# Reordering of DMA issue and tensor-engine work in the routing, attention-output and feed-forward phases

A Trainium2 kernel in raw Bass, reviewed for correctness before it was run.

## The reference

~~~python
import numpy as np
import jax
import jax.numpy as jnp
def _softmax(x, axis=-1):
    return jax.nn.softmax(x, axis=axis)
def _gelu(x):
    return jax.nn.gelu(x, approximate=True)
def _silu(x):
    return jax.nn.silu(x)
def _sigmoid(x):
    return jax.nn.sigmoid(x)
def _layernorm(x, axis=-1, eps=1e-05):
    m = jnp.mean(x, axis=axis, keepdims=True)
    v = jnp.var(x, axis=axis, keepdims=True)
    return (x - m) / jnp.sqrt(v + eps)
def _scatter_add(tgt, idx, src, axis=0):
    return tgt.at[idx].add(src)
def _segment_sum(src, seg, n):
    return jax.ops.segment_sum(src, seg, n)
kernel_name = 'mk_seq_postln_d2_jaxref_r8_d08b66'
def setup_inputs(seed: int=0):
    np.random.seed(seed)
    _w = jnp.asarray
    def _L0_attn_setup():
        import jax, jax.numpy as jnp
        import numpy as np
        EPS = 1e-15
        HEAD_DIM = 32
        PAD_VAL = 1.0
        key = jax.random.key(seed)
        k1, k2, k3, k4 = jax.random.split(key, 4)
        B, N, C = (2, 512, 256)
        s = 1.0 / np.sqrt(C).astype(np.float32)
        x = jax.random.normal(k1, (B, N, C), jnp.float32)
        w_qkv = jax.random.normal(k2, (3 * C, C), jnp.float32) * s
        w_proj = jax.random.normal(k3, (C, C), jnp.float32) * s
        b_proj = jax.random.normal(k4, (C,), jnp.float32) * 0.01
        return {'x': x, 'w_qkv': w_qkv, 'w_proj': w_proj, 'b_proj': b_proj}
    _L0_attn_in = _L0_attn_setup()
    def _L0_ffn_setup():
        import jax, jax.numpy as jnp
        import numpy as np
        TOP_K = 4
        NUM_EXPERTS = 16
        key = jax.random.key(seed)
        ks = jax.random.split(key, 6)
        B, S, H, I, E = (2, 128, 256, 224, NUM_EXPERTS)
        return {'x': jax.random.normal(ks[0], (B, S, H), dtype=jnp.float32), 'router_w': jax.random.normal(ks[1], (E, H), dtype=jnp.float32) * 0.02, 'expert_bias': jnp.zeros((E,), dtype=jnp.float32), 'gate_proj': jax.random.normal(ks[2], (E, H, I), dtype=jnp.float32) * 0.02, 'up_proj': jax.random.normal(ks[3], (E, H, I), dtype=jnp.float32) * 0.02, 'down_proj': jax.random.normal(ks[4], (E, I, H), dtype=jnp.float32) * 0.02}
    _L0_ffn_in = _L0_ffn_setup()
    def _L1_attn_setup():
        import jax, jax.numpy as jnp
        import numpy as np
        B, S, E, H = (2, 256, 256, 16)
        NOPE, ROPE, VD = (128, 64, 128)
        QH = NOPE + ROPE
        LORA = 64
        ROPE_THETA = 10000.0
        EPS = 1e-06
        def _rope(xp, cos, sin):
            d2 = xp.shape[-1] // 2
            x1, x2 = (xp[..., :d2], xp[..., d2:])
            return jnp.concatenate([x1 * cos - x2 * sin, x2 * cos + x1 * sin], axis=-1)
        key = jax.random.key(seed)
        ks = jax.random.split(key, 5)
        sd = lambda n: 1.0 / np.sqrt(n)
        return {'x': jax.random.normal(ks[0], (B, S, E), jnp.float32), 'wq': jax.random.normal(ks[1], (E, H * QH), jnp.float32) * sd(E), 'wkv_a': jax.random.normal(ks[2], (E, LORA + ROPE), jnp.float32) * sd(E), 'wkv_b': jax.random.normal(ks[3], (LORA, H * (NOPE + VD)), jnp.float32) * sd(LORA), 'wo': jax.random.normal(ks[4], (H * VD, E), jnp.float32) * sd(H * VD), 'kv_norm_scale': jnp.ones((LORA,), jnp.float32)}
    _L1_attn_in = _L1_attn_setup()
    def _L1_ffn_setup():
        import jax, jax.numpy as jnp
        import numpy as np
        DIM = 256
        HID = 704
        ZERO_POINT = 128.0
        def _qlinear(x, wq, scale):
            W = (wq.astype(jnp.float32) - ZERO_POINT) * scale[:, None]
            return jnp.einsum('bsd,hd->bsh', x, W)
        key = jax.random.key(seed)
        ks = jax.random.split(key, 7)
        B, S = (4, 256)
        sg = jax.random.uniform(ks[1], (HID,)) * (0.02 / np.sqrt(DIM)) + 0.0001
        su = jax.random.uniform(ks[3], (HID,)) * (0.02 / np.sqrt(DIM)) + 0.0001
        sd = jax.random.uniform(ks[5], (DIM,)) * (0.02 / np.sqrt(HID)) + 0.0001
        return {'x': jax.random.normal(ks[0], (B, S, DIM), dtype=jnp.float32), 'wq_gate': jax.random.randint(ks[2], (HID, DIM), 0, 32, dtype=jnp.int32), 's_gate': sg, 'wq_up': jax.random.randint(ks[4], (HID, DIM), 0, 32, dtype=jnp.int32), 's_up': su, 'wq_down': jax.random.randint(ks[6], (DIM, HID), 0, 32, dtype=jnp.int32), 's_down': sd}
    _L1_ffn_in = _L1_ffn_setup()
    _d = {'L0_attn_x': _L0_attn_in['x'], 'L0_attn_w_qkv': _L0_attn_in['w_qkv'], 'L0_attn_w_proj': _L0_attn_in['w_proj'], 'L0_attn_b_proj': _L0_attn_in['b_proj'], 'L0_ffn_router_w': _L0_ffn_in['router_w'], 'L0_ffn_expert_bias': _L0_ffn_in['expert_bias'], 'L0_ffn_gate_proj': _L0_ffn_in['gate_proj'], 'L0_ffn_up_proj': _L0_ffn_in['up_proj'], 'L0_ffn_down_proj': _L0_ffn_in['down_proj'], 'L1_attn_wq': _L1_attn_in['wq'], 'L1_attn_wkv_a': _L1_attn_in['wkv_a'], 'L1_attn_wkv_b': _L1_attn_in['wkv_b'], 'L1_attn_wo': _L1_attn_in['wo'], 'L1_attn_kv_norm_scale': _L1_attn_in['kv_norm_scale'], 'L1_ffn_wq_gate': _L1_ffn_in['wq_gate'], 'L1_ffn_s_gate': _L1_ffn_in['s_gate'], 'L1_ffn_wq_up': _L1_ffn_in['wq_up'], 'L1_ffn_s_up': _L1_ffn_in['s_up'], 'L1_ffn_wq_down': _L1_ffn_in['wq_down'], 'L1_ffn_s_down': _L1_ffn_in['s_down']}
    _x0 = _d['L0_attn_x']
    _d['L0_attn_x'] = jax.random.normal(jax.random.fold_in(jax.random.key(seed), 1), (2, 1024, 256), dtype=_x0.dtype)
    del _x0
    return _d
def reference(L0_attn_x, L0_attn_w_qkv, L0_attn_w_proj, L0_attn_b_proj, L0_ffn_router_w, L0_ffn_expert_bias, L0_ffn_gate_proj, L0_ffn_up_proj, L0_ffn_down_proj, L1_attn_wq, L1_attn_wkv_a, L1_attn_wkv_b, L1_attn_wo, L1_attn_kv_norm_scale, L1_ffn_wq_gate, L1_ffn_s_gate, L1_ffn_wq_up, L1_ffn_s_up, L1_ffn_wq_down, L1_ffn_s_down):
    def _L0_attn_ref(x, w_qkv, w_proj, b_proj):
        import jax, jax.numpy as jnp
        import numpy as np
        EPS = 1e-15
        HEAD_DIM = 32
        PAD_VAL = 1.0
        B, N, C = x.shape
        d = HEAD_DIM
        h = C // d
        qkv = (x @ w_qkv.T).reshape(B, N, 3, C)
        q, k, v = (qkv[:, :, 0], qkv[:, :, 1], qkv[:, :, 2])
        def to_heads(t):
            return t.reshape(B, N, h, d).transpose(0, 2, 3, 1)
        q = jax.nn.relu(to_heads(q))
        k = jax.nn.relu(to_heads(k))
        v = to_heads(v)
        v_pad = jnp.pad(v, ((0, 0), (0, 0), (0, 1), (0, 0)), constant_values=PAD_VAL)
        vk = jnp.einsum('bhen,bhdn->bhed', v_pad, k)
        out = jnp.einsum('bhed,bhdn->bhen', vk, q)
        out = out[:, :, :-1] / (out[:, :, -1:] + EPS)
        out = out.reshape(B, C, N).transpose(0, 2, 1)
        return out @ w_proj.T + b_proj
    def _L0_ffn_ref(x, router_w, expert_bias, gate_proj, up_proj, down_proj):
        import jax, jax.numpy as jnp
        import numpy as np
        TOP_K = 4
        NUM_EXPERTS = 16
        logits = jnp.einsum('bsh,eh->bse', x, router_w) + expert_bias
        scores = jax.nn.softmax(logits, axis=-1)
        top_w, top_idx = jax.lax.top_k(scores, TOP_K)
        top_w = top_w / jnp.sum(top_w, axis=-1, keepdims=True)
        g = jnp.einsum('bsh,khe->bske', x, gate_proj)
        u = jnp.einsum('bsh,khe->bske', x, up_proj)
        act = jax.nn.silu(g) * u
        out = jnp.einsum('bske,keh->bskh', act, down_proj)
        sel = jnp.take_along_axis(out, top_idx[..., None], axis=2)
        return jnp.sum(sel * top_w[..., None], axis=2)
    def _L1_attn_ref(x, wq, wkv_a, wkv_b, wo, kv_norm_scale):
        import jax, jax.numpy as jnp
        import numpy as np
        B, S, E, H = (2, 256, 256, 16)
        NOPE, ROPE, VD = (128, 64, 128)
        QH = NOPE + ROPE
        LORA = 64
        ROPE_THETA = 10000.0
        EPS = 1e-06
        def _rope(xp, cos, sin):
            d2 = xp.shape[-1] // 2
            x1, x2 = (xp[..., :d2], xp[..., d2:])
            return jnp.concatenate([x1 * cos - x2 * sin, x2 * cos + x1 * sin], axis=-1)
        b, s, _ = x.shape
        q = (x @ wq).reshape(b, s, H, QH).transpose(0, 2, 1, 3)
        q_nope, q_pe = (q[..., :NOPE], q[..., NOPE:])
        kva = x @ wkv_a
        ckv, k_pe = (kva[..., :LORA], kva[..., LORA:])
        ckv = ckv * jax.lax.rsqrt(jnp.mean(ckv * ckv, axis=-1, keepdims=True) + EPS)
        ckv = ckv * kv_norm_scale
        kv = (ckv @ wkv_b).reshape(b, s, H, NOPE + VD).transpose(0, 2, 1, 3)
        k_nope, v = (kv[..., :NOPE], kv[..., NOPE:])
        pos = jnp.arange(s, dtype=jnp.float32)
        inv = 1.0 / ROPE_THETA ** (jnp.arange(0, ROPE, 2, dtype=jnp.float32) / ROPE)
        ang = pos[:, None] * inv
        cos, sin = (jnp.cos(ang), jnp.sin(ang))
        q_pe = _rope(q_pe, cos, sin)
        k_pe = _rope(k_pe[:, None, :, :], cos, sin)
        qs = jnp.concatenate([q_nope, q_pe], axis=-1)
        ks_ = jnp.concatenate([k_nope, jnp.broadcast_to(k_pe, (b, H, s, ROPE))], axis=-1)
        scale = QH ** (-0.5)
        scores = jnp.einsum('bhqd,bhkd->bhqk', qs, ks_) * scale
        causal = jnp.tril(jnp.ones((s, s), dtype=bool))
        scores = jnp.where(causal, scores, jnp.finfo(scores.dtype).min)
        attn = jax.nn.softmax(scores, axis=-1)
        out = jnp.einsum('bhqk,bhkd->bhqd', attn, v)
        out = out.transpose(0, 2, 1, 3).reshape(b, s, H * VD)
        return out @ wo
    def _L1_ffn_ref(x, wq_gate, s_gate, wq_up, s_up, wq_down, s_down):
        import jax, jax.numpy as jnp
        import numpy as np
        DIM = 256
        HID = 704
        ZERO_POINT = 128.0
        def _qlinear(x, wq, scale):
            W = (wq.astype(jnp.float32) - ZERO_POINT) * scale[:, None]
            return jnp.einsum('bsd,hd->bsh', x, W)
        gate = _qlinear(x, wq_gate, s_gate)
        gate = jax.nn.silu(gate)
        up = _qlinear(x, wq_up, s_up)
        return _qlinear(gate * up, wq_down, s_down)
    x = L0_attn_x
    x = _layernorm(x + _L0_attn_ref(x, L0_attn_w_qkv, L0_attn_w_proj, L0_attn_b_proj), axis=-1)
    x = _layernorm(x + _L0_ffn_ref(x, L0_ffn_router_w, L0_ffn_expert_bias, L0_ffn_gate_proj, L0_ffn_up_proj, L0_ffn_down_proj), axis=-1)
    x = _layernorm(x + _L1_attn_ref(x, L1_attn_wq, L1_attn_wkv_a, L1_attn_wkv_b, L1_attn_wo, L1_attn_kv_norm_scale), axis=-1)
    x = _layernorm(x + _L1_ffn_ref(x, L1_ffn_wq_gate, L1_ffn_s_gate, L1_ffn_wq_up, L1_ffn_s_up, L1_ffn_wq_down, L1_ffn_s_down), axis=-1)
    return x
_drawn_inputs = setup_inputs
def setup_inputs(seed=0):
    import zlib
    import numpy as np
    out = dict(_drawn_inputs(seed))
    spreads = {'L0_ffn_expert_bias': (0.0, 0.8), 'L1_attn_kv_norm_scale': (1.0, 0.2)}
    factors = {'L0_attn_b_proj': 4.906,
     'L0_ffn_router_w': 8.0,
     'L0_ffn_gate_proj': 7.002,
     'L0_ffn_up_proj': 6.913,
     'L0_ffn_down_proj': 6.912,
     'L1_ffn_s_gate': 8.0,
     'L1_ffn_s_up': 8.0,
     'L1_ffn_s_down': 8.0}
    for name, (base, spread) in spreads.items():
        noise = np.random.default_rng([zlib.crc32(name.encode()), seed]).standard_normal(out[name].shape)
        drawn = base * np.exp(spread * noise) if base else spread * noise
        out[name] = jnp.asarray(drawn.astype(out[name].dtype))
    for name, factor in factors.items():
        out[name] = (out[name] * factor).astype(out[name].dtype)
    return out
~~~

## The kernel before

This version passed the check below.

Parts that the change does not touch are left out, as marked.

~~~python
from contextlib import ExitStack
import numpy as np
import concourse.bass as bass
from concourse import mybir
F32 = mybir.dt.float32
F32R = mybir.dt.float32r
BF16 = mybir.dt.bfloat16
I32 = mybir.dt.int32
U32 = mybir.dt.uint32
ALU = mybir.AluOpType
ACT = mybir.ActivationFunctionType
AX_X = mybir.AxisListType.X
P = 128
B, S, C = 2, 1024, 256
T = B * S
NT = T // P
KC = C // P
WIDE = 512
NCH = T // WIDE
EPS_LN = 1e-5
EPS_DEN = 1e-15
HD = 32
E, TOPK, I = 16, 4, 224
IH = I // 2
SLOT_TILES = T * TOPK // P + E - 1
WIDTH_HOT = 86
ROW = C + E
FAR = 2048
H, NOPE, ROPE, VD, LORA = 16, 128, 64, 128, 64
QH = NOPE + ROPE
SCALE = QH ** -0.5
EPS_RMS = 1e-6
QT = S // P
PAIRS = H // 2
MASKED = -1e30
HID = 704
ZERO_POINT = 128.0
HT = [(n * P, min(P, HID - n * P)) for n in range((HID + P - 1) // P)]
# ... lines 39 to 75 left out
class Memory:
# ... lines 77 to 85 left out
    def sb(self, name, shape, dt=F32):
        return self.stack.enter_context(self.nc.sbuf_tensor(f"{self.name}_{name}", shape, dt))
    def ps(self, name, shape, dt=F32):
        return self.stack.enter_context(self.nc.psum_tensor(f"{self.name}_{name}", shape, dt))
    def sem(self, name):
        self.sems.append(self.nc.alloc_semaphore(f"{self.name}_{name}"))
# ... lines 92 to 100 left out
def phase_linear_attention(nc, bank, cst_tile, table_in, cst, bf, x_tok, xT, z, x_in, xT_in, wqkvT_in, wprojT_in,
                           bproj_in, w_gu, weights_loaded, logit_ps, gate_in, up_in, zero, sums, power, x_rows, router_w,
                           router_b, router_loaded, routerT_in, bias_in, zeroed, rows_stored):
    LATE = 5
    PASSES = ((0, 0), (1, 0), (0, 1))
    PER = P // HD
    NUM = P + PER
    with Memory(nc, "lin") as m:
# ... lines 109 to 128 left out
        W_PARTS = (slice(C, 3 * C), slice(0, C))
        CT = WIDE // P
# ... lines 131 to 140 left out
        with nc.Block() as block:
            @block.sync
            def _(sp):
# ... lines 144 to 157 left out
                for e in range(E):
                    for a, src in enumerate((gate_in, up_in)):
                        sp.dma_start(gu[:, e, :, a * I:(a + 1) * I], src[e].rearrange("(k p) n -> p k n", p=P)
                                     ).then_inc(weights_loaded, 16)
                for g in range(NCH):
                    sp.wait_ge(norm.x_sb, (g + 1) * NT // NCH)
# ... lines 164 to 398 left out
def phase_route(nc, bank, cst, xT, logit_ps, bias, router_loaded, slot_row, slot_far, tile_is, tile_expert, wqk, wo,
                wqk_rows, vo, wqk_stored, wqT_in, wq_in, wkvbT_in, wo_in, w_down, weights_loaded, down_in, x_rows, rows_stored):
    N = NT * E
    ST = SLOT_TILES
    with Memory(nc, "route") as m:
# ... lines 404 to 433 left out
        is_lo = m.sb("is_lo", [P, 4, TOPK, P], F32R)
        HOT = 8
        is_hi = m.sb("is_hi", [P, HOT, WIDTH_HOT], F32R)
        token1 = m.sb("token1", [P, NT])
        empty = m.sb("empty", [P, ST])
        far = m.sb("far", [P, 1])
        slot_f = m.sb("slot_f", [P, ST])
        spare = m.sb("spare", [P, ST])
        token1_i = m.sb("token1_i", [P, NT], I32)
        ends = m.sb("ends", [P, ST, E + 1])
        n_ends = m.sb("n_ends", [1, ST])
        HG = 2
        wqT = m.sb("wqT", [P, 2, HG, C])
        wvT = xT[:, 0, :].rearrange("p (h x) -> p h x", h=H)
        wkT = xT[:, 1, 0:H * LORA].rearrange("p (h x) -> p h x", h=H)
        rope_loaded, wk_loaded, kv_loaded, zero_sb = (m.sem(n) for n in ("rope_loaded", "wk_loaded", "kv_loaded", "zero_sb"))
        wq_loaded = [m.sem(f"wq_loaded{s}") for s in range(2)]
        a_mm, a_sb, vo_mm, vo_sb, vo_lo_sb = (m.sem(n) for n in ("a_mm", "a_sb", "vo_mm", "vo_sb", "vo_lo_sb"))
        place_sb, dve_sb, count_mm, hot_sb, lo_sb, slot_mm = (
            m.sem(n) for n in ("place_sb", "dve_sb", "count_mm", "hot_sb", "lo_sb", "slot_mm"))
        expo_sb, shifted_sb, chosen_sb, spread_sb, lo4_sb, weight_sb = (
            m.sem(n) for n in ("expo_sb", "shifted_sb", "chosen_sb", "spread_sb", "lo4_sb", "weight_sb"))
        KEYS_AT = {8 + 9 * i: 2 + i for i in range(6)}
        VALUES_AT = {12 + 9 * i: 2 + i for i in range(6)}
        VALUES_LOW_AT = {19 + 9 * i: 2 + i for i in range(5)}
        rank_ps = bank[:, 1, 0:N]
        tally_ps = bank[:, 2, 0:N]
        slot_ps = bank[:, 3, 0:WIDTH_HOT]
        by_e = lambda a: a.rearrange("p (t e) -> p t e", e=E)
        over_e = lambda a: a.unsqueeze(2).to_broadcast([P, NT, E])
        with nc.Block() as block:
            @block.sync
            def _(sp):
                kvT = wkvbT_in.rearrange("(h x) l -> x h l", x=NOPE + VD)
                nopeT = wqT_in.rearrange("(h x) c -> x h c", x=QH)
                for g in range(2):
                    sp.dma_start(wqT[:, g], nopeT[0:NOPE, g * HG:(g + 1) * HG]).then_inc(wq_loaded[g], 16)
                sp.dma_start(wkT, kvT[0:NOPE]).then_inc(wk_loaded, 16)
                sp.wait_ge(zero_sb, 1)
                for odd in range(2):
                    sp.dma_start(wvT.rearrange("p (n two) x -> p two n x", two=2)[:, odd, :, odd * LORA:(odd + 1) * LORA],
                                 kvT.rearrange("x (n two) l -> x two n l", two=2)[NOPE:NOPE + VD, odd]).then_inc(kv_loaded, 16)
                sp.dma_start(wo[:], wo_in.rearrange("(h v) c -> v h c", v=VD)).then_inc(kv_loaded, 16)
                for k in range(KC):
                    sp.dma_start(wqk[:, k].rearrange("p (h x) -> p h x", h=H)[:, :, LORA:2 * LORA],
                                 wq_in[k * P:(k + 1) * P, :].rearrange("p (h x) -> p h x", h=H)[:, :, NOPE:QH]
                                 ).then_inc(rope_loaded, 16)
                sp.dma_start(w_down[:].rearrange("p (e k n) -> p e k n", e=E, k=2),
                             down_in.rearrange("e (k p) n -> p e k n", p=IH)).then_inc(weights_loaded, 16)
                for g in range(2, H // HG):
                    sp.wait_ge(a_mm, g - 1)
                    sp.dma_start(wqT[:, g % 2], nopeT[0:NOPE, g * HG:(g + 1) * HG]).then_inc(wq_loaded[g % 2], 16)
                sp.wait_ge(rope_loaded, 16 * KC)
                sp.wait_ge(a_sb, H // HG)
                for k in range(KC):
                    sp.dma_start(wqk_rows.rearrange("n p k x -> p k n x")[:, k],
                                 wqk[:, k].rearrange("p (n x) -> p n x", x=2 * P)).then_inc(wqk_stored, 16)
            @block.tensor
            def _(pe):
                def fold_keys(g):
                    if g == 1:
                        pe.wait_ge(shifted_sb, 1)
                    pe.wait_ge(wk_loaded, 16)
                    pe.wait_ge(wq_loaded[g % 2], 16 * (g // 2 + 1))
                    if g >= 2:
                        pe.wait_ge(a_sb, g - 1)
                    for k in range(KC):
                        for i in range(HG):
                            mm = nc.tensor.matmul(bank[:, 4 + g % 2, (k * HG + i) * LORA:(k * HG + i + 1) * LORA],
                                                  wqT[:, g % 2, i, k * P:(k + 1) * P], wkT[:, g * HG + i, :],
                                                  start=True, stop=True)
                    mm.then_inc(a_mm, 1)
                def fold_values(n):
                    pe.wait_ge(kv_loaded, 16 * 3)
                    if n >= 2:
                        pe.wait_ge(vo_lo_sb, n - 1)
                    for odd in range(2):
                        mm = nc.tensor.matmul(bank[:, 6 + n % 2, 0:C], wvT[:, 2 * n + odd, :], wo[:, 2 * n + odd, :],
                                              start=odd == 0, stop=odd == 1)
                    mm.then_inc(vo_mm, 1)
                pe.wait_ge(chosen_sb, 1)
                flat = chosen[:].rearrange("p t e -> p (t e)")
                nc.tensor.matmul(rank_ps, cst["before"], flat, start=True, stop=True)
                nc.tensor.matmul(tally_ps, ones[:, 0:P], flat, start=True, stop=True).then_inc(count_mm, 1)
                for g in range(2):
                    fold_keys(g)
                    fold_values(g)
                for n in range(NT * TOPK):
                    t, k = divmod(n, TOPK)
                    if t % 2:
                        pe.wait_ge(lo4_sb, t // 2 + 1)
                    else:
                        pe.wait_ge(lo_sb, t // 2 * TOPK + k + 1)
                    pe.wait_ge(hot_sb, n + 1)
                    nc.tensor.matmul(slot_ps, is_lo[:, t % 4, k, :], is_hi[:, n % HOT],
                                     start=n == 0, stop=n == NT * TOPK - 1).then_inc(slot_mm, 1)
                    if n in KEYS_AT:
                        fold_keys(KEYS_AT[n])
                    if n in VALUES_AT:
                        fold_values(VALUES_AT[n])
            @block.scalar
            def _(act):
                act.wait_ge(shifted_sb, 1)
                nc.scalar.activation(expo[:], shifted[:], ACT.Exp).then_inc(expo_sb, 1)
                act.wait_ge(weight_sb, 1)
                act.dma_start(x_rows[:, C:ROW].rearrange("(t p) e -> p t e", p=P), weight[:]).then_inc(rows_stored, 16)
                for g in range(H // HG):
                    act.wait_ge(a_mm, g + 1)
                    for k in range(KC):
                        ins = nc.scalar.copy(
                            wqk[:, k].rearrange("p (h x) -> p h x", h=H)[:, g * HG:(g + 1) * HG, 0:LORA],
                            bank[:, 4 + g % 2, k * HG * LORA:(k + 1) * HG * LORA].rearrange("p (h x) -> p h x", h=HG))
                    ins.then_inc(a_sb, 1)
                    act.wait_ge(vo_mm, g + 1)
                    nc.scalar.copy(vo[:, 0, g, :], bank[:, 6 + g % 2, 0:C]).then_inc(vo_sb, 1)
            @block.gpsimd
            def _(pool):
                nc.gpsimd.memset(wvT, 0.0).then_inc(zero_sb, 1)
                token = Count(spread_sb, pool)
                token.up(nc.gpsimd.iota(token1_i[:], pattern=[[P, NT]], base=1, channel_multiplier=1))
                token.settle()
                token.up(nc.gpsimd.tensor_copy(token1[:], token1_i[:]))
                pool.wait_ge(place_sb, 1)
                for t in range(0, NT, 2):
                    if t >= 4:
                        pool.wait_ge(slot_mm, (t - 3) * TOPK)
                    for k in range(TOPK):
                        n = t * TOPK + k
                        nc.gpsimd.tensor_scalar(is_lo[:, t % 4, k, :], cst["iota"], lo[:, n:n + 1], None,
                                                ALU.is_equal).then_inc(lo_sb, 1)
            @block.vector
            def _(dve):
                step = Count(dve_sb, dve)
                v = nc.vector
                step.up(v.memset(ones[:], 1.0))
                step.up(v.memset(ties_so_far[:, 0:1], 0.0))
                step.up(v.memset(earlier[:, 0, :], 0.0))
                dve.wait_ge(router_loaded, 32)
                step.up(v.tensor_tensor(logit[:], logit_ps, bias[:].unsqueeze(1).to_broadcast([P, NT, E]), ALU.add))
                step.settle()
                for t in range(NT):
                    step.up(v.max(top[:, t, :], logit[:, t, :]))
                step.settle()
                v.tensor_tensor(shifted[:], logit[:], over_e(top[:, :, 0]), ALU.subtract).then_inc(shifted_sb, 1)
                fourth = over_e(top[:, :, TOPK - 1])
                step.up(v.tensor_tensor(above[:], logit[:], fourth, ALU.is_gt))
                step.up(v.tensor_tensor(tie[:], logit[:], fourth, ALU.is_equal))
                step.settle()
                step.up(v.tensor_reduce(n_above[:], above[:], AX_X, ALU.add))
                step.up(v.tensor_tensor_scan(ties_so_far[:, 1:1 + N], ones[:], tie[:].rearrange("p t e -> p (t e)"), 0.0,
# ... lines 584 to 679 left out
def phase_experts(nc, bank, cst, w_gu, w_down, weights_loaded, weights_need, zeroed, rows_stored, x_rows, sums,
                  slot_row, slot_far, tile_is, tile_expert):
    AHEAD = 3
    with Memory(nc, "moe") as m:
# ... lines 684 to 688 left out
        hid = m.sb("hid", [P, 2, I])
        hidT = m.sb("hidT", [IH, 2, 2, P])
        y = m.sb("y", [P, 2, C])
        names = ("xT_mm", "xT_sb", "gu_mm", "gate_sb", "hid_sb", "hidT_mm", "hidT_sb", "y_mm", "y_sb")
# ... lines 693 to 697 left out
        gu_ps = [bank[:, 2 + s, 0:2 * I] for s in range(2)]
        hidT_ps = [bank[0:IH, 4 + s, 0:2 * P] for s in range(2)]
        y_ps = [bank[:, 6 + s, 0:C] for s in range(2)]
        ST = SLOT_TILES
        FIRST = 4
        ROUND = 12
        LAST = FIRST + (ST - FIRST) // ROUND * ROUND
# ... lines 705 to 719 left out
        with nc.Block() as block:
# ... lines 721 to 753 left out
            def _(pe):
# ... lines 755 to 773 left out
                def turn_hid(u, r):
# ... lines 775 to 777 left out
                    for k in range(2):
                        mm = nc.tensor.transpose(hidT_ps[s][:, k * P:(k + 1) * P], hid[:, s, k * IH:(k + 1) * IH],
                                                 cst["ident"])
                    mm.then_inc(hidT_mm, 1)
                def down(u, r, e):
# ... lines 783 to 785 left out
                    for k in range(2):
                        mm = nc.tensor.matmul(y_ps[s], hidT[:, s, k, :], w_down[:, bass.ds(e * 2 * C + k * C, C)],
                                              start=k == 0, stop=k == 1)
                    mm.then_inc(y_mm, 1)
                expert = {}
                def step(u, r):
# ... lines 792 to 803 left out
                    if r >= 1:
                        down(u, r - 1, expert[r - 1])
                pe.wait_ge(weights_loaded, weights_need)
                turn_x(0, 0)
                expert[0] = expert_of(0, 0)
# ... lines 809 to 869 left out
class Latent:
    GT = 4
    G = QT // GT
# ... lines 873 to 907 left out
    def input_rest(self, engine, k):
        engine.wait_ge(self.x_sb, 1)
        engine.tensor_tensor(self.x_hl[:, 1, k], self.x_own[:, k], self.x_hl[:, 0, k].bitcast(F32), ALU.subtract)
    def project(self, pe, tiles=range(QT)):
        pe.wait_ge(self.loaded, 32)
        for t in tiles:
# ... lines 914 to 984 left out
def phase_collect(nc, bank, cst, power, sums, z, x_tok, xT, x_hl, latent_of, cst_turned, turned_in, turned_loaded):
    with Memory(nc, "collect") as m:
        odd = m.sb("odd", [P, NT, C])
        GT = 4
        G = NT // GT
        OWN = S // WIDE
# ... lines 991 to 997 left out
        with nc.Block() as block:
# ... lines 999 to 1065 left out
            def _(pe):
# ... lines 1067 to 1082 left out
                pe.wait_ge(xT_sb, KC)
                latent.project(pe, range(GT))
                turn(1)
                pe.wait_ge(xT_sb, OWN * KC)
                latent.project(pe, range(GT, QT))
                turn(2)
                latent.turn(pe)
# ... lines 1090 to 1118 left out
def phase_attention(nc, name, bank, cst_turned, turned_loaded, bf, xT, x_hl, wqk_rows, w_raw, w_hl, k_hl, v_hl, oT, last_den):
    NB, BW = 4, 2 * P
    AHEAD = 2
    CHUNKS = S // WIDE
    QC = 2 * CHUNKS
    cos, sin = cst_turned[:, 0], cst_turned[:, 1]
    groups = [(i, jj) for i in range(NB) for jj in range(i + 1)]
    NG = len(groups)
    first_of = [groups.index((i, 0)) for i in range(NB)]
    last_of = [groups.index((i, i)) for i in range(NB)]
    STEPS = PAIRS * NG
# ... lines 1130 to 1136 left out
    NP = len(pieces)
    block_needs = [1 + max(y for y in range(NP) if pieces[y][0] // 2 == i) for i in range(NB)]
    NEXT_PIECES = [0, 0, 1, 2, 3, 3, 3, 3, 3, 3]
    OWN_PIECES = [2, 1] + [0] * (NG - 2)
    FIRST_PIECES = [3, 3, 2] + [0] * (NG - 3)
    EARLY = NP - sum(FIRST_PIECES)
    SPREAD_AT = {4: [(1, 0)], 5: [(1, 1)], 8: [(1, 2)], 1: [(0, 3)]}
    INVERT_AT = {1: (-1, 0), 2: (-1, 1), 3: (0, 0), 4: (0, 1), 5: (1, 0), 6: (1, 1), 7: (2, 0), 8: (2, 1)}
    PRODUCT_AT = {3: -1, 5: 0, 7: 1, 9: 2}
# ... lines 1146 to 1467 left out
                    for item in aside(n, x):
                        beside(item)
                    if x in INVERT_AT:
                        i, half = INVERT_AT[x]
                        if n * NB + i >= 0:
                            invert(n * NB + i, half)
def phase_output(nc, name, bank, cst, power, x_tok, oT, last_den, vo, b, latent_of=None, x_hl=None, quantised=None):
    with Memory(nc, name) as m:
        z = x_tok
        norm = LayerNorm(nc, m, z, x_tok, power, b * QT, QT, 2)
        y_mm, z_sb, x_mm, hi_sb, lo_sb = (m.sem(n) for n in ("y_mm", "z_sb", "x_mm", "hi_sb", "lo_sb"))
        GT = 4
        units = [(g, k) for g in range(NT // GT) for k in range(KC)] if x_hl is not None else []
        early = len(units) // B
        x_ps = [bank[:, 4 + n, :] for n in range(4)]
        latent = latent_of(m, b + 1) if latent_of else None
        y_ps = [bank[:, n, 0:C] for n in range(4)]
        o_hl = m.sb("o_hl", [P, 2, 2, PAIRS, P], F32R)
        o_hi_sb, o_lo_sb = m.sem("o_hi_sb"), m.sem("o_lo_sb")
        rden = m.sb("rden", [P, 2, P])
        rden_sb, divided = m.sem("rden_sb"), m.sem("divided")
        LATE = 2
        PASSES = ((0, 0), (0, 1), (1, 0))
        with nc.Block() as block:
            @block.sync
            def _(sp):
                if latent:
                    latent.load(sp)
                if quantised:
                    quantised.load(sp)
            @block.tensor
            def _(pe):
                def turn(n):
                    g, k = units[n]
                    if n >= 4:
                        pe.wait_ge(lo_sb, n - 3)
                    for i in range(GT):
                        t = g * GT + i
                        if t >= QT:
                            pe.wait_ge(norm.x_sb, t - QT + 1)
                        mm = nc.tensor.transpose(x_ps[n % 4][:, i * P:(i + 1) * P], x_tok[:, t, k * P:(k + 1) * P],
                                                 cst["ident"])
                    mm.then_inc(x_mm, 1)
                if latent:
                    latent.project(pe)
                for n in range(early):
                    turn(n)
                for t in range(QT):
                    if latent and t == 3:
                        latent.turn(pe)
                    if t >= 4:
                        pe.wait_ge(z_sb, t - 3)
                    pe.wait_ge(o_hi_sb, t + 1)
                    for i, (os, vs) in enumerate(PASSES):
                        if os:
                            pe.wait_ge(o_lo_sb, t + 1)
                        for n in range(PAIRS):
                            mm = nc.tensor.matmul(y_ps[t % 4], o_hl[:, t % 2, os, n, :], vo[:, vs, n, :],
                                                  start=i == 0 and n == 0, stop=i == len(PASSES) - 1 and n == PAIRS - 1)
                    mm.then_inc(y_mm, 1)
                for n in range(early, len(units)):
                    turn(n)
            @block.scalar
            def _(act):
                def o_high(t):
                    if t >= 2:
                        act.wait_ge(y_mm, t - 1)
                    if t >= QT - LATE:
                        act.wait_ge(divided, t - QT + LATE + 1)
                    nc.scalar.copy(o_hl[:, t % 2, 0], oT[:, :, t * P:(t + 1) * P]).then_inc(o_hi_sb, 1)
                def high(n):
                    g, k = units[n]
                    act.wait_ge(x_mm, n + 1)
                    nc.scalar.copy(x_hl[:, 0, k, g * WIDE:(g + 1) * WIDE], x_ps[n % 4]).then_inc(hi_sb, 1)
                for t in range(2):
                    o_high(t)
                for n in range(early):
                    high(n)
                if latent:
                    latent.highs(act)
                for t in range(2, QT):
                    o_high(t)
                    if latent and t == 3:
                        latent.key_highs(act)
                for n in range(early, len(units)):
                    high(n)
            @block.gpsimd
            def _(pool):
                def o_low(t):
                    pool.wait_ge(o_hi_sb, t + 1)
                    nc.gpsimd.tensor_tensor(o_hl[:, t % 2, 1], oT[:, :, t * P:(t + 1) * P], o_hl[:, t % 2, 0].bitcast(F32),
                                            ALU.subtract).then_inc(o_lo_sb, 1)
                if latent:
                    latent.make_ones(pool)
                for t in range(2):
                    o_low(t)
                if latent:
                    latent.rms(pool)
                for t in range(2, QT):
                    o_low(t)
                    if t % 2:
                        norm.deviations(pool, (t - 3) // 2)
                norm.deviations(pool, norm.groups - 1)
            @block.vector
            def _(dve):
                def low(n):
                    g, k = units[n]
                    dve.wait_ge(hi_sb, n + 1)
                    at = slice(g * WIDE, (g + 1) * WIDE)
                    nc.vector.tensor_tensor(x_hl[:, 1, k, at], x_ps[n % 4], x_hl[:, 0, k, at].bitcast(F32),
                                            ALU.subtract).then_inc(lo_sb, 1)
                for n in range(LATE):
                    own = oT[:, PAIRS - 1, S - (LATE - n) * P:S - (LATE - n - 1) * P]
                    nc.vector.reciprocal(rden[:, n % 2, :], last_den[:, n * P:(n + 1) * P]).then_inc(rden_sb, 1)
                    dve.wait_ge(rden_sb, n + 1)
                    nc.vector.tensor_tensor(own, own, rden[:, n % 2, :], ALU.mult).then_inc(divided, 1)
                if latent:
                    latent.begin(dve)
                    for g in range(latent.G):
                        latent.copy_raw(dve, g)
                    latent.finish_rows(dve)
                for n in range(early):
                    low(n)
                for t in range(QT):
                    if latent and t == 4:
                        latent.key_rest(dve)
                    if latent and t == 2:
                        latent.weights(dve)
                    if latent and t in (5, 6):
                        latent.input_rest(dve, t - 5)
                    dve.wait_ge(y_mm, t + 1)
                    nc.vector.tensor_tensor(z[:, b * QT + t, :], y_ps[t % 4], x_tok[:, b * QT + t, :],
                                            ALU.add).then_inc(z_sb, 1)
                    if quantised and t == 3:
                        quantised.shift(nc, dve)
                    if t % 2:
                        dve.wait_ge(z_sb, t + 1)
                        norm.statistics(dve, t // 2)
                        if t >= 2:
                            norm.normalise(dve, t // 2 - 1)
                norm.normalise(dve, QT // 2 - 1)
                for n in range(early, len(units)):
                    low(n)
class QuantisedWeights:
    def __init__(self, m, xT, gateT_in, upT_in, downT_in, s_gate_in, s_up_in, s_down_in):
        self.scale_ins = s_gate_in, s_up_in, s_down_in
        self.ins = gateT_in, upT_in, downT_in
        self.gate_up = xT.rearrange("p k t -> p (k t)")[:, 0:2 * KC * HID].rearrange("p (a k n) -> p a k n", a=2, k=KC
                                                                                     ).bitcast(I32)
        self.down = m.sb("raw_down", [P, len(HT), C], I32)
        self.w = m.sb("w", [P, 2, KC, HID], F32R)
        self.w_down = m.sb("w_down", [P, len(HT), C], F32R)
        self.s_gate = m.sb("s_gate", [P, len(HT)])
        self.s_up = m.sb("s_up", [P, len(HT)])
        self.s_down = m.sb("s_down", [P, C])
        self.loaded, self.w_sb, self.scales = m.sem("raw_loaded"), m.sem("w_sb"), m.sem("scales")
    def shift(self, nc, dve):
        dve.wait_ge(self.loaded, 16 * 6)
        whole = HID // P
        rest = HT[whole][1]
        for dst, src in ((self.w[:, 0], self.gate_up[:, 0]), (self.w[:, 1], self.gate_up[:, 1]),
                         (self.w_down[:, 0:whole, :], self.down[:, 0:whole, :]),
                         (self.w_down[0:rest, whole, :], self.down[0:rest, whole, :])):
            nc.vector.tensor_scalar(dst, src, -ZERO_POINT, None, ALU.add).then_inc(self.w_sb, 1)
    def load(self, sp):
        gateT_in, upT_in, downT_in = self.ins
        whole = HID // P * P
        for a, src in enumerate((gateT_in, upT_in)):
# ... lines 1636 to 1644 left out
        sp.dma_start(self.s_down[:], s_down_in.partition_broadcast(P)).then_inc(self.scales, 16)
def phase_feed_forward(nc, bank, x_hl, x_tok, power, quantised, out):
    NHT = len(HT)
    with Memory(nc, "ffn") as m:
        w, down = quantised.w, quantised.w_down
        s_gate, s_up, s_down, scales = quantised.s_gate, quantised.s_up, quantised.s_down, quantised.scales
        gate = m.sb("gated", [P, 2, WIDE])
        hid = m.sb("hid", [P, 2, WIDE])
        hid_hl = m.sb("hid_hl", [P, 2, 2, NHT, WIDE], F32R)
        scaled = m.sb("scaled", [P, 2, C])
        z = x_tok
        norm = LayerNorm(nc, m, z, x_tok, power, 0, NT, 2)
        stored = m.sem("stored")
        pad_sb = m.sem("pad_sb")
        gu_mm, gate_sb, hid_sb, hi_sb, lo_sb, y_mm, scaled_sb, z_sb = (
            m.sem(n) for n in ("gu_mm", "gate_sb", "hid_sb", "hi_sb", "lo_sb", "y_mm", "scaled_sb", "z_sb"))
        CT = WIDE // P
        FIRST_DOWN = 2
        norm_at = {ch * NHT + FIRST_DOWN + 2 * (i + 1): (ch - 1) * CT // 2 + i for ch in range(1, NCH) for i in range(CT // 2)}
        with nc.Block() as block:
            @block.sync
            def _(sp):
                for g in range(norm.groups):
                    sp.wait_ge(norm.x_sb, 2 * (g + 1))
                    at = slice(2 * g, 2 * (g + 1))
                    sp.dma_start(out.rearrange("(t p) c -> p t c", p=P)[:, at, :], x_tok[:, at, :]).then_inc(stored, 16)
                sp.wait_ge(stored, 16 * norm.groups)
            @block.tensor
            def _(pe):
                def gate_up(ch, n):
                    h0, hw = HT[n]
                    x = ch * NHT + n
                    if x >= 2:
                        pe.wait_ge(hid_sb, x - 1)
                    for a in range(2):
                        for i in range(2 * KC):
                            part, k = divmod(i, KC)
                            mm = nc.tensor.matmul(bank[0:hw, 2 * (x % 2) + a, :], w[:, a, k, h0:h0 + hw],
                                                  x_hl[:, part, k, ch * WIDE:(ch + 1) * WIDE],
                                                  start=i == 0, stop=i == 2 * KC - 1)
                    mm.then_inc(gu_mm, 1)
                def down_of(t):
                    ch, i = divmod(t, CT)
                    if t >= 4:
                        pe.wait_ge(z_sb, t - 3)
                    for part in range(2):
                        for n, (h0, hw) in enumerate(HT):
                            if t % CT == 0:
                                pe.wait_ge(lo_sb if part else hi_sb, ch * NHT + n + 1)
                            mm = nc.tensor.matmul(bank[:, 4 + t % 4, 0:C], hid_hl[:, part, ch % 2, n, i * P:(i + 1) * P],
                                                  down[:, n, :], start=part == 0 and n == 0,
                                                  stop=part == 1 and n == NHT - 1)
                    mm.then_inc(y_mm, 1)
                pe.wait_ge(quantised.w_sb, 4)
                pe.wait_ge(pad_sb, 2)
                for ch in range(NCH):
                    for n in range(NHT):
                        gate_up(ch, n)
                        if ch and 0 <= n - FIRST_DOWN < CT:
                            down_of((ch - 1) * CT + n - FIRST_DOWN)
                for t in range(NT - CT, NT):
                    down_of(t)
            @block.scalar
            def _(act):
                def high(x):
                    n, ch = x % NHT, x // NHT
                    hw = HT[n][1]
                    act.wait_ge(hid_sb, x + 1)
                    if n == 0 and ch >= 2:
                        act.wait_ge(y_mm, (ch - 1) * CT)
                    nc.scalar.copy(hid_hl[0:hw, 0, ch % 2, n, :], hid[0:hw, x % 2, :]).then_inc(hi_sb, 1)
                act.wait_ge(scales, 16 * (2 * NHT + 1))
                for x in range(NCH * NHT):
                    n = x % NHT
                    hw = HT[n][1]
                    act.wait_ge(gu_mm, x + 1)
                    if x >= 2:
                        act.wait_ge(hid_sb, x - 1)
                    nc.scalar.activation(gate[0:hw, x % 2, :], bank[0:hw, 2 * (x % 2), :], ACT.Silu,
                                         scale=s_gate[0:hw, n:n + 1]).then_inc(gate_sb, 1)
                    if x:
                        high(x - 1)
                high(NCH * NHT - 1)
            @block.gpsimd
            def _(pool):
                last = HT[NHT - 1][1]
                nc.gpsimd.memset(hid_hl[last:P, :, :, NHT - 1, :].bitcast(F32), 0.0).then_inc(pad_sb, 1)
                nc.gpsimd.memset(down[last:P, NHT - 1, :].bitcast(F32), 0.0).then_inc(pad_sb, 1)
                for x in range(NCH * NHT):
                    n, ch = x % NHT, x // NHT
                    hw = HT[n][1]
                    if x in norm_at:
                        norm.deviations(pool, norm_at[x])
                    pool.wait_ge(hi_sb, x + 1)
                    nc.gpsimd.tensor_tensor(hid_hl[0:hw, 1, ch % 2, n, :], hid[0:hw, x % 2, :],
                                            hid_hl[0:hw, 0, ch % 2, n, :].bitcast(F32), ALU.subtract).then_inc(lo_sb, 1)
                for g in range((NT - CT) // 2 - 1, NT // 2):
                    norm.deviations(pool, g)
# ... lines 1743 to 1770 left out
def program(nc, x, xT_in, wqkvT, wprojT, bproj, routerT, rbias, gate, up, down, wqT, wq, wkva, wkvbT, wo, kvscale,
            gateT, s_gate, upT, s_up, downT, s_down, table, turned_in, out):
    x_rows = nc.dram_tensor("x_rows", (T, ROW), F32).ap()
    wqk_rows = nc.dram_tensor("wqk_rows", (PAIRS, P, KC, 2 * P), F32).ap()
    sums = [nc.dram_tensor(f"sums{s}", (FAR + P, C), F32).ap() for s in range(2)]
    with Memory(nc, "all") as m:
# ... lines 1777 to 1789 left out
        with Memory(nc, "early") as me:
            z = me.sb("z", [P, NT, C])
            weights_loaded = me.sem("weights_loaded")
            zero = me.sb("zero", [P, C])
            router_w = me.sb("router_w", [P, KC, E])
# ... lines 1795 to 1801 left out
            phase_linear_attention(nc, bank, cst_tile, table, cst, bf, x_tok, xT, z, x, xT_in, wqkvT, wprojT, bproj,
                                   w_gu, weights_loaded, logit_ps, gate, up, zero, sums, power, x_rows, router_w, router_b,
                                   router_loaded, routerT, rbias, zeroed, rows_stored)
            slot_row = me.sb("slot_row", [P, SLOT_TILES], I32)
            slot_far = me.sb("slot_far", [P, SLOT_TILES], I32)
            tile_is = me.sb("tile_is", [P, SLOT_TILES * E])
            tile_expert = me.sb("tile_expert", [1, SLOT_TILES], I32)
            w_down = me.sb("w_down", [IH, E * 2 * C])
            phase_route(nc, bank, cst, xT, logit_ps, router_b, router_loaded, slot_row, slot_far, tile_is, tile_expert,
                        z[:].rearrange("p (k t) c -> p k (t c)", k=KC), x_tok, wqk_rows, vo, wqk_stored, wqT, wq, wkvbT, wo,
                        w_down, weights_loaded, down, x_rows, rows_stored)
            phase_experts(nc, bank, cst, w_gu, w_down, weights_loaded, 16 * (2 * E + 1), zeroed, rows_stored, x_rows,
                          sums, slot_row, slot_far, tile_is, tile_expert)
        with Memory(nc, "late") as ml:
# ... lines 1816 to 1840 left out
def kernel(**a):
# ... lines 1842 to 1845 left out
    ins = {
        "x": x, "xT": x.T, "wqkvT": turned("L0_attn_w_qkv"), "wprojT": turned("L0_attn_w_proj"), "bproj": a["L0_attn_b_proj"],
        "routerT": turned("L0_ffn_router_w"), "rbias": a["L0_ffn_expert_bias"], "gate": a["L0_ffn_gate_proj"],
        "up": a["L0_ffn_up_proj"], "down": a["L0_ffn_down_proj"], "wqT": turned("L1_attn_wq"), "wq": a["L1_attn_wq"],
        "wkva": a["L1_attn_wkv_a"], "wkvbT": turned("L1_attn_wkv_b"), "wo": a["L1_attn_wo"],
        "kvscale": a["L1_attn_kv_norm_scale"], "gateT": turned("L1_ffn_wq_gate"), "s_gate": a["L1_ffn_s_gate"],
# ... lines 1852 to 1856 left out
    for name, v in ins.items():
        v = np.ascontiguousarray(v)
        arrays[f"in_{name}"] = v
        aps.append(nc.dram_tensor(f"in_{name}", v.shape, mybir.dt.from_np(v.dtype), kind="ExternalInput").ap())
    out = nc.dram_tensor("out_x", (T, C), F32, kind="ExternalOutput").ap()
# ... lines 1862 to 1865 left out
~~~

## The change

The change takes work off critical paths without altering any arithmetic. In routing, the double-buffered `wqT` reloads go ahead of the rope columns on the sync queue, and the large `w_down` load moves to the scalar queue. In the attention-output phase, the next batch's latent projection starts after the first output tile, with its transposes and key splits one tile later. In the feed-forward phase, the wait for zero padding moves to the first down-projection that reads the padding.

~~~diff
--- before.py
+++ after.py
@@ -473,17 +473,15 @@
                 for odd in range(2):
                     sp.dma_start(wvT.rearrange("p (n two) x -> p two n x", two=2)[:, odd, :, odd * LORA:(odd + 1) * LORA],
                                  kvT.rearrange("x (n two) l -> x two n l", two=2)[NOPE:NOPE + VD, odd]).then_inc(kv_loaded, 16)
                 sp.dma_start(wo[:], wo_in.rearrange("(h v) c -> v h c", v=VD)).then_inc(kv_loaded, 16)
+                for g in range(2, H // HG):
+                    sp.wait_ge(a_mm, g - 1)
+                    sp.dma_start(wqT[:, g % 2], nopeT[0:NOPE, g * HG:(g + 1) * HG]).then_inc(wq_loaded[g % 2], 16)
                 for k in range(KC):
                     sp.dma_start(wqk[:, k].rearrange("p (h x) -> p h x", h=H)[:, :, LORA:2 * LORA],
                                  wq_in[k * P:(k + 1) * P, :].rearrange("p (h x) -> p h x", h=H)[:, :, NOPE:QH]
                                  ).then_inc(rope_loaded, 16)
-                sp.dma_start(w_down[:].rearrange("p (e k n) -> p e k n", e=E, k=2),
-                             down_in.rearrange("e (k p) n -> p e k n", p=IH)).then_inc(weights_loaded, 16)
-                for g in range(2, H // HG):
-                    sp.wait_ge(a_mm, g - 1)
-                    sp.dma_start(wqT[:, g % 2], nopeT[0:NOPE, g * HG:(g + 1) * HG]).then_inc(wq_loaded[g % 2], 16)
                 sp.wait_ge(rope_loaded, 16 * KC)
                 sp.wait_ge(a_sb, H // HG)
                 for k in range(KC):
                     sp.dma_start(wqk_rows.rearrange("n p k x -> p k n x")[:, k],
@@ -536,8 +534,10 @@
                 act.wait_ge(shifted_sb, 1)
                 nc.scalar.activation(expo[:], shifted[:], ACT.Exp).then_inc(expo_sb, 1)
                 act.wait_ge(weight_sb, 1)
                 act.dma_start(x_rows[:, C:ROW].rearrange("(t p) e -> p t e", p=P), weight[:]).then_inc(rows_stored, 16)
+                act.dma_start(w_down[:].rearrange("p (e k n) -> p e k n", e=E, k=2),
+                              down_in.rearrange("e (k p) n -> p e k n", p=IH)).then_inc(weights_loaded, 16)
                 for g in range(H // HG):
                     act.wait_ge(a_mm, g + 1)
                     for k in range(KC):
                         ins = nc.scalar.copy(
@@ -1507,14 +1507,14 @@
                             pe.wait_ge(norm.x_sb, t - QT + 1)
                         mm = nc.tensor.transpose(x_ps[n % 4][:, i * P:(i + 1) * P], x_tok[:, t, k * P:(k + 1) * P],
                                                  cst["ident"])
                     mm.then_inc(x_mm, 1)
-                if latent:
-                    latent.project(pe)
                 for n in range(early):
                     turn(n)
                 for t in range(QT):
-                    if latent and t == 3:
+                    if latent and t == 1:
+                        latent.project(pe)
+                    if latent and t == 4:
                         latent.turn(pe)
                     if t >= 4:
                         pe.wait_ge(z_sb, t - 3)
                     pe.wait_ge(o_hi_sb, t + 1)
@@ -1546,9 +1546,9 @@
                 if latent:
                     latent.highs(act)
                 for t in range(2, QT):
                     o_high(t)
-                    if latent and t == 3:
+                    if latent and t == 4:
                         latent.key_highs(act)
                 for n in range(early, len(units)):
                     high(n)
             @block.gpsimd
@@ -1588,9 +1588,9 @@
                     latent.finish_rows(dve)
                 for n in range(early):
                     low(n)
                 for t in range(QT):
-                    if latent and t == 4:
+                    if latent and t == 5:
                         latent.key_rest(dve)
                     if latent and t == 2:
                         latent.weights(dve)
                     if latent and t in (5, 6):
@@ -1684,8 +1684,10 @@
                                                   start=i == 0, stop=i == 2 * KC - 1)
                     mm.then_inc(gu_mm, 1)
                 def down_of(t):
                     ch, i = divmod(t, CT)
+                    if t == 0:
+                        pe.wait_ge(pad_sb, 2)
                     if t >= 4:
                         pe.wait_ge(z_sb, t - 3)
                     for part in range(2):
                         for n, (h0, hw) in enumerate(HT):
@@ -1695,9 +1697,8 @@
                                                   down[:, n, :], start=part == 0 and n == 0,
                                                   stop=part == 1 and n == NHT - 1)
                     mm.then_inc(y_mm, 1)
                 pe.wait_ge(quantised.w_sb, 4)
-                pe.wait_ge(pad_sb, 2)
                 for ch in range(NCH):
                     for n in range(NHT):
                         gate_up(ch, n)
                         if ch and 0 <= n - FIRST_DOWN < CT:
~~~

## The check

The check is the build for the chip, then a run in the instruction-level simulator with its race detector on. The run must end, and the outputs must be finite and agree with the reference within bounds. The ways it can end:

A. it passes
B. a data race: two accesses to the same memory (SBUF, PSUM or DRAM) that nothing orders, a PSUM bank conflict among them
C. a semaphore race: a wait that different increments can meet, or an increment or clear that is not ordered with a wait and can change what the wait sees
D. deadlock or hang: instructions wait on each other for ever, whether the build finds the cycle, the simulator stops, or the run times out
E. NaN or inf turns up in an output or on the way
F. wrong values: finite, but they differ from the reference by more than the check allows
G. a read of memory that was never written or still holds another tile's data, or an access out of bounds
H. the build refuses the kernel: no space, an operand or instruction that the hardware rules do not allow, or a check of the builder such as low-precision accumulation
I. the chip stops the program with an error

## The review, before the run

**Latent work inside `phase_output` (least trusted, because much of `Latent` is not shown).**
- Tensor queue is now y(0), `project`, y(1), y(2), y(3), `turn`, y(4).
- y(0) needs `o_hi_sb` 1 and `o_lo_sb` 1. Scalar issues `o_high(0)` and `o_high(1)` before `latent.highs`. Pool issues `o_low(0)` and `o_low(1)` before `latent.rms`. So y(0) does not depend on `project`, and `project` is reached.
- DVE sits in `copy_raw` and `finish_rows` before its first add. The tensor engine waits on `z_sb` only from `t >= 4`, and that wait comes after `latent.turn`. No cycle.
- Scalar: `o_high(4)` waits `y_mm` 3, that is y(0) to y(2), all issued before `turn`. `key_highs` then waits on `turn`. Before `turn`, y(3) needs `o_high(3)`, already done.
- Pool: `o_low(3)` is followed by `deviations(0)`, which needs `statistics` of group 0 at DVE `t == 1`, so `y_mm` 2. `o_low(4)` then follows. No cycle.
- DVE: `key_rest` at `t == 5` follows the add that waited `y_mm` 5, so `turn` has finished. Before, it ran at `t == 4` after `y_mm` 4, with `turn` ahead of y(3). The implied ordering moved by one on both sides.
- Lost implied ordering: `y_mm >= 1` no longer means `project` is finished. DVE passes through every `copy_raw` before its adds, and scalar reaches `key_highs` only after `y_mm` 3, so no shown consumer relied on it.
- PSUM: y tiles use banks 0–3. Raw banks 0 and 1 would already have collided with unguarded y(0) and y(1) in the passing version. `turn` in banks 0–3 would have collided there too. Banks 4–7 serve `x_ps`, but the unit logic, which turns tiles below `QT` early, only fits the `b = 1` call; the latent call is for batch `b + 1`. The two uses should not coexist.

**`wqT` slots in `phase_route`.**
- `sp.wait_ge(a_mm, g - 1)` still guards each reload behind `fold_keys(g-2)`. `fold_keys(g)` waits `16 * (g // 2 + 1)`. Only position in the queue changed.
- The sync queue now blocks until `a_mm` 6 before the rope loads. `fold_keys(5)` runs at n = 35 and needs `wq_loaded`, `wk_loaded`, `a_sb` and the slot loop. `kv_loaded`'s three DMAs are issued before the blocking loop. The only visible wait on `rope_loaded` is on the sync queue itself.
- Rope DMAs write `LORA:2 * LORA` of each head while scalar copies write `0:LORA`. They are disjoint.
- Stores still wait `rope_loaded` 32 and `a_sb` 8.

**`w_down` on the scalar queue.**
- It is issued after `weight_sb`, which does not depend on the key folds. Nothing in the shown routing code reads `w_down`.
- `weights_loaded` totals 32·16 from gate/up plus 16, which is 528. `phase_experts` waits `16 * (2 * E + 1)` = 528, the full sum, so no subset of increments meets it, whichever queue lands first.
- 112 partitions × 32 runs of 1 KiB is 3584 runs, far below the per-engine descriptor limit. No cast or accumulation is involved, so the scalar queue may issue it.

**`pad_sb` in the feed-forward phase.**
- The pads are `hid_hl[64:128, ..., 5, :]` and `down[64:128, 5, :]`. Only `down_of` reads them. `gate_up` reads `w` and `x_hl`.
- The first `down_of` call is `t = 0`, at `ch = 1, n = 2`, and it waits `pad_sb` 2 before its matmuls. Later calls follow on the same queue.
- Scalar and Pool writes to block 5 cover `0:hw` = 0:64, disjoint from the memset. Writes to blocks 0–4 touch other columns.

**Names, shapes, numerics.** `nopeT`, `down_in` and `w_down` are in scope at their new places. Operands, accumulation order and start/stop flags are unchanged, so values should match the earlier version.

Chances: A 91%, B 3%, C 1%, D 3%, E 0.5%, F 0.5%, G 0.5%, H 0.5%, I 0%.

Forecast: A.

## The result

The version failed with a data race.

~~~text
RaceCondition: Serialization hazard (Pool instruction with Q7 core 0 writing SBUF partitions 64-79 then Pool instruction with Q7 core 4 writing SBUF partitions 64-79): the earlier instruction is Pool instruction #641 and engine Pool is only synchronized with Pool instructions through #639 when the current instruction issues; two Q7 cores both reading, or both writing, the same 16 SBUF partitions at the same time can corrupt data and hang the Pool engine (seen on trn2 hardware). Make the Pool engine wait for the earlier instruction's completion before it issues the current one.
Earlier instruction:
I-15243 :  PL Memset out=[dt.float32@late_w_down_set+99584:[[1536, 64], [1, 256]]] mode=Const constant=0  update:S[ffn_pad_sb]++1
Current instruction:
I-15245 :  PL TensorTensor wait:S[ffn_hi_sb]>=1 out=[dt.float32r@ffn_hid_hl_set+6144:[[12288, 128], [1, 512]]] in=[dt.float32@ffn_hid_set:[[1024, 128], [1, 512]], dt.float32@ffn_hid_hl_set:[[12288, 128], [1, 512]]] op=AluOpType.subtract  update:S[ffn_lo_sb]++1
~~~

## The repair

A later version passed the same check. Against the failing version:

~~~diff
--- before.py
+++ after.py
@@ -1725,18 +1725,19 @@
                                          scale=s_gate[0:hw, n:n + 1]).then_inc(gate_sb, 1)
                     if x:
                         high(x - 1)
                 high(NCH * NHT - 1)
             @block.gpsimd
             def _(pool):
                 last = HT[NHT - 1][1]
                 nc.gpsimd.memset(hid_hl[last:P, :, :, NHT - 1, :].bitcast(F32), 0.0).then_inc(pad_sb, 1)
                 nc.gpsimd.memset(down[last:P, NHT - 1, :].bitcast(F32), 0.0).then_inc(pad_sb, 1)
+                pool.wait_ge(pad_sb, 2)
                 for x in range(NCH * NHT):
                     n, ch = x % NHT, x // NHT
                     hw = HT[n][1]
                     if x in norm_at:
                         norm.deviations(pool, norm_at[x])
                     pool.wait_ge(hi_sb, x + 1)
                     nc.gpsimd.tensor_tensor(hid_hl[0:hw, 1, ch % 2, n, :], hid[0:hw, x % 2, :],
                                             hid_hl[0:hw, 0, ch % 2, n, :].bitcast(F32), ALU.subtract).then_inc(lo_sb, 1)
                 for g in range((NT - CT) // 2 - 1, NT // 2):
~~~

## Why

The fault is in `phase_feed_forward`. It comes from moving one wait on the tensor queue:

- removed from the head of the queue: `pe.wait_ge(pad_sb, 2)`, which stood before the first `gate_up`;
- added inside `down_of`: `if t == 0:` `pe.wait_ge(pad_sb, 2)`.

For the data the tensor engine reads, the new place is enough. The zeroed rows are read only by the down projection. But the old wait also held back Pool, by a long way round. Before the change, `gate_up(0, 0)` could not start until both memsets were complete. Its `gu_mm` released the scalar activation. That led through `gate_sb` and `hid_sb` to `high(0)`, whose `hi_sb` released Pool's `pool.wait_ge(hi_sb, x + 1)` for x = 0. (The producer of `hid_sb` is in lines left out; the waits fix its place in the chain.) So Pool's first subtraction was ordered after Pool's own memsets.

After the change, on the tensor queue the chain to `hi_sb` 1 begins at `pe.wait_ge(quantised.w_sb, 4)` alone. The moved wait is first met at ch = 1, n = 2, that is at step x = 8. Nothing then tells Pool that its memsets are complete when the subtraction of x = 0 issues. Program order on Pool does not tell it either.

The addresses in the message agree:

- `last` is 704 − 640 = 64. A row of `w_down` has 6·256 = 1536 elements, so `down[last:P, NHT - 1, :]` starts at 64·1536 + 5·256 = 99584. That is the memset's `w_down_set+99584` over 64 partitions.
- A row of `hid_hl` has 2·2·6·512 = 12288 elements. Part 1, slot 0, block 0 starts at 2·6·512 = 6144. With `wait:S[ffn_hi_sb]>=1`, this is the subtraction of x = 0. The first key of `norm_at` is 10, so no deviation work comes before it.

The two instructions write different tensors, so no byte is written twice. The hazard is over partitions and cores. By the message, the memset that starts at partition 64 has Q7 core 0 writing partitions 64–79. The 128-partition subtraction has core 4 writing the same 16 partitions. Two cores may then write those partitions at once, and the checker refuses that.

The repair is one line, `pool.wait_ge(pad_sb, 2)`, between the memsets and the loop. Each memset adds 1, so 2 is reached only when both are complete. Every later Pool instruction of the phase is therefore ordered after both. This is a cure, since it puts the missing order back where it is needed. It also leaves the tensor engine free to begin `gate_up` before the padding is done.

The repair touches nothing else, and the version with it passed. So the moved `w_down` load, the reordered `wqT` loads and the later `project`, `turn`, `key_highs` and `key_rest` have nothing to do with the fault.

The message names only the second memset, #641, and says Pool is synchronized through #639. If the `hid_hl` memset is #640, it was unordered in the same way; the numbering is an inference. The report also does not settle whether the two instructions overlapped in simulated time, as it speaks of synchronization only.

## On a chip

Yes in principle: the tool message says that two Q7 cores writing the same 16 partitions at once can corrupt data and hang the Pool engine, and that this was seen on trn2 hardware. The Trainium skill's GPSIMD Engine Reference page supports one half of the mechanism, stating that one Pool instruction does not wait for another core's share of the one before. Its map of core k to partitions 16k to 16k+15 would put core 4 on partitions 64–79 in both instructions, so the clash of two cores there rests on the tool message. Whether the memset would really still be running after the matmuls, the activation and the copies that lead to `hi_sb` 1 is not shown.

## The review in hindsight

The step that went wrong is: "Scalar and Pool writes to block 5 cover `0:hw` = 0:64, disjoint from the memset. Writes to blocks 0–4 touch other columns." It took disjoint bytes as enough between two Pool instructions. It did not ask which Q7 cores serve each one, or what completion orders them.

The review also confined the moved wait to its data readers: "Only `down_of` reads them." In `phase_output` it did look for ordering lost through `y_mm`. It did not do the same for `pad_sb`.

The code shows the loss. The removed line was the only link in the printed code from `pad_sb` back to Pool's first subtraction, through `gu_mm`, `gate_sb`, `hid_sb` and `hi_sb`. The Pool block has two memsets and then a loop that, before x = 10, waits only on `hi_sb`. The memset slices begin at partition `last` = 64, while the first loop instruction begins at partition 0 and spans 128. That different start is the visible sign that the split over cores may differ. The exact mapping, core 0 on partitions 64–79, is plain only from the tool message.

The conclusions on `w_down`, the `wqT` reloads and the latent work stand: those lines are unchanged in the version that passed.

## What to carry to other kernels

When a wait is moved later or onto a narrower path, list every engine it ordered through the chains behind it, including the engine that produced the increment, and not only the reader it was written for.

On Pool, disjoint bytes do not make two instructions independent. Where, as here, they start at different partitions, work out which 16-partition groups different Q7 cores may write or read at once, and put a completion wait on the Pool queue between them. Program order on that queue is not such a wait.
